# Moving the low-part split of the FFN token tiles from the Vector engine to GpSimd, with deeper tile prefetch and matching epilogues

A Trainium2 kernel in raw Bass, reviewed for correctness before it was run.

## The reference

~~~python
import numpy as np
import jax
import jax.numpy as jnp
def _softmax(x, axis=-1):
    return jax.nn.softmax(x, axis=axis)
def _gelu(x):
    return jax.nn.gelu(x, approximate=True)
def _silu(x):
    return jax.nn.silu(x)
def _sigmoid(x):
    return jax.nn.sigmoid(x)
def _layernorm(x, axis=-1, eps=1e-05):
    m = jnp.mean(x, axis=axis, keepdims=True)
    v = jnp.var(x, axis=axis, keepdims=True)
    return (x - m) / jnp.sqrt(v + eps)
def _scatter_add(tgt, idx, src, axis=0):
    return tgt.at[idx].add(src)
def _segment_sum(src, seg, n):
    return jax.ops.segment_sum(src, seg, n)
kernel_name = 'mk_xattn_ffn_d1_seqx_r4_75c39f'
def setup_inputs(seed: int=0):
    np.random.seed(seed)
    _w = jnp.asarray
    def _rec_inputs():
        import jax
        import jax.numpy as jnp
        _rk = jax.random.key(seed)
        x = -0.000125 + 0.9999 * jax.random.normal(jax.random.fold_in(_rk, 1), (8, 256, 512), jnp.float32)
        _lenS = 256 - jax.random.randint(jax.random.fold_in(_rk, 7), (8,), 0, max(1, 256 // 4) + 1, jnp.int32)
        _lenS2 = 256 - jax.random.randint(jax.random.fold_in(_rk, 8), (8,), 0, max(1, 256 // 4) + 1, jnp.int32)
        _ctx_2048P = jax.random.normal(jax.random.fold_in(_rk, 11), (8, 16, 512), jnp.float32)
        _ctx_2048c = jax.random.dirichlet(jax.random.fold_in(_rk, 511), 0.3 * jnp.ones((16,), jnp.float32), (8, 256))
        _ctx_2048t = jnp.einsum('bsk,bkd->bsd', _ctx_2048c, _ctx_2048P)
        _ctx_2048t = _ctx_2048t * jax.lax.rsqrt(jnp.mean(jnp.square(_ctx_2048t)) + 1e-12) * 0.953939
        ctx_2048 = -1.52775e-05 + 0.999936 * (_ctx_2048t + 0.3 * jax.random.normal(jax.random.fold_in(_rk, 611), (8, 256, 512), jnp.float32))
        return (x, ctx_2048)
    x, ctx_2048 = _rec_inputs()
    def _L0_xattn_setup():
        import jax, jax.numpy as jnp
        import numpy as np
        B, DIM1, DIM2, LATENT, T = (16, 256, 256, 128, 512)
        LN_EPS = 1e-05
        key = jax.random.key(seed)
        ks = jax.random.split(key, 8)
        def xavier(k, shape):
            fan_out, fan_in = shape
            std = float(np.sqrt(2.0 / (fan_in + fan_out)))
            return jax.random.normal(k, shape, dtype=jnp.float32) * std
        return {'input1': jax.random.normal(ks[0], (B, DIM1, T), dtype=jnp.float32), 'input2': jax.random.normal(ks[1], (B, DIM2, T), dtype=jnp.float32), 'theta_w': xavier(ks[2], (LATENT, DIM2)), 'theta_b': jnp.zeros((LATENT,), jnp.float32), 'phi_w': xavier(ks[3], (LATENT, DIM1)), 'phi_b': jnp.zeros((LATENT,), jnp.float32), 'g_w': xavier(ks[4], (LATENT, DIM1)), 'g_b': jnp.zeros((LATENT,), jnp.float32), 'ln_gamma': jnp.ones((LATENT, T), jnp.float32), 'ln_beta': jnp.zeros((LATENT, T), jnp.float32), 'out_w': xavier(ks[5], (DIM2, LATENT)), 'out_b': jnp.zeros((DIM2,), jnp.float32)}
    _L0_xattn_all = _L0_xattn_setup()
    _L0_xattn_in = {k: v for k, v in _L0_xattn_all.items() if k in ('theta_w', 'theta_b', 'phi_w', 'phi_b', 'g_w', 'g_b', 'ln_gamma', 'ln_beta', 'out_w', 'out_b')}
    del _L0_xattn_all
    def _L0_ffn_setup():
        import jax, jax.numpy as jnp
        import numpy as np
        TOP_K = 8
        NORM_TOPK_PROB = True
        key = jax.random.key(seed)
        k1, k2, k3, k4, k5 = jax.random.split(key, 5)
        B, S, H, E, I = (2, 512, 512, 32, 192)
        scale = 0.02
        return {'x': jax.random.normal(k1, (B, S, H), dtype=jnp.float32), 'gate_w': jax.random.normal(k2, (E, H), dtype=jnp.float32) * scale, 'w_gate': jax.random.normal(k3, (E, H, I), dtype=jnp.float32) * scale, 'w_up': jax.random.normal(k4, (E, H, I), dtype=jnp.float32) * scale, 'w_down': jax.random.normal(k5, (E, I, H), dtype=jnp.float32) * scale}
    _L0_ffn_all = _L0_ffn_setup()
    _L0_ffn_in = {k: v for k, v in _L0_ffn_all.items() if k in ('gate_w', 'w_gate', 'w_up', 'w_down')}
    del _L0_ffn_all
    return {'x': x, 'ctx_2048': ctx_2048, 'L0_xattn_theta_w': _L0_xattn_in['theta_w'], 'L0_xattn_theta_b': _L0_xattn_in['theta_b'], 'L0_xattn_phi_w': _L0_xattn_in['phi_w'], 'L0_xattn_phi_b': _L0_xattn_in['phi_b'], 'L0_xattn_g_w': _L0_xattn_in['g_w'], 'L0_xattn_g_b': _L0_xattn_in['g_b'], 'L0_xattn_ln_gamma': _L0_xattn_in['ln_gamma'], 'L0_xattn_ln_beta': _L0_xattn_in['ln_beta'], 'L0_xattn_out_w': _L0_xattn_in['out_w'], 'L0_xattn_out_b': _L0_xattn_in['out_b'], 'L0_ffn_gate_w': _L0_ffn_in['gate_w'], 'L0_ffn_w_gate': _L0_ffn_in['w_gate'], 'L0_ffn_w_up': _L0_ffn_in['w_up'], 'L0_ffn_w_down': _L0_ffn_in['w_down']}
def reference(x, ctx_2048, L0_xattn_theta_w, L0_xattn_theta_b, L0_xattn_phi_w, L0_xattn_phi_b, L0_xattn_g_w, L0_xattn_g_b, L0_xattn_ln_gamma, L0_xattn_ln_beta, L0_xattn_out_w, L0_xattn_out_b, L0_ffn_gate_w, L0_ffn_w_gate, L0_ffn_w_up, L0_ffn_w_down):
    import jax
    import jax.numpy as jnp
    def _L0_xattn_ref(input1, input2, theta_w, theta_b, phi_w, phi_b, g_w, g_b, ln_gamma, ln_beta, out_w, out_b):
        import jax, jax.numpy as jnp
        import numpy as np
        B, DIM1, DIM2, LATENT, T = (16, 256, 256, 128, 512)
        LN_EPS = 1e-05
        theta_x = jnp.einsum('ld,bdt->btl', theta_w, input2) + theta_b
        phi_x = jnp.einsum('ld,bdt->blt', phi_w, input1) + phi_b[:, None]
        scores = jnp.einsum('btl,bls->bts', theta_x, phi_x)
        p = jax.nn.softmax(scores, axis=-1)
        g_x = jnp.einsum('ld,bdt->btl', g_w, input1) + g_b
        t_x = jnp.einsum('bts,bsl->blt', p, g_x)
        mu = jnp.mean(t_x, axis=(1, 2), keepdims=True)
        var = jnp.var(t_x, axis=(1, 2), keepdims=True)
        h = (t_x - mu) * jax.lax.rsqrt(var + LN_EPS) * ln_gamma + ln_beta
        h = jax.nn.relu(h)
        w_t = jnp.einsum('ol,blt->bot', out_w, h) + out_b[None, :, None]
        return w_t + input2
    def _L0_ffn_ref(x, gate_w, w_gate, w_up, w_down):
        import jax, jax.numpy as jnp
        import numpy as np
        TOP_K = 8
        NORM_TOPK_PROB = True
        B, S, H = x.shape
        E = gate_w.shape[0]
        xt = x.reshape(-1, H)
        T = xt.shape[0]
        router_logits = xt @ gate_w.T
        routing_weights = jax.nn.softmax(router_logits.astype(jnp.float32), axis=-1)
        top_w, top_idx = jax.lax.top_k(routing_weights, TOP_K)
        rows = jnp.arange(T)[:, None]
        full_w = jnp.zeros_like(routing_weights).at[rows, top_idx].set(top_w)
        if NORM_TOPK_PROB:
            denom = jnp.clip(full_w.sum(axis=-1, keepdims=True), 1e-09, None)
            full_w = full_w / denom
        full_w = full_w.astype(x.dtype)
        g = jax.nn.silu(jnp.einsum('th,ehi->eti', xt, w_gate))
        u = jnp.einsum('th,ehi->eti', xt, w_up)
        y = jnp.einsum('eti,eih->eth', g * u, w_down)
        out = jnp.einsum('eth,te->th', y, full_w)
        return out.reshape(B, S, H)
    x = x + _L0_xattn_ref(_layernorm(x, axis=-1), ctx_2048, L0_xattn_theta_w, L0_xattn_theta_b, L0_xattn_phi_w, L0_xattn_phi_b, L0_xattn_g_w, L0_xattn_g_b, L0_xattn_ln_gamma, L0_xattn_ln_beta, L0_xattn_out_w, L0_xattn_out_b)
    x = x + _L0_ffn_ref(_layernorm(x, axis=-1), L0_ffn_gate_w, L0_ffn_w_gate, L0_ffn_w_up, L0_ffn_w_down)
    return x
_drawn_inputs = setup_inputs
def setup_inputs(seed=0):
    import zlib
    import numpy as np
    out = dict(_drawn_inputs(seed))
    spreads = {'L0_xattn_theta_b': (0.0, 0.1),
     'L0_xattn_phi_b': (0.0, 2.0),
     'L0_xattn_g_b': (0.0, 0.1),
     'L0_xattn_ln_gamma': (1.0, 0.2),
     'L0_xattn_ln_beta': (0.0, 0.1),
     'L0_xattn_out_b': (0.0, 0.8)}
    factors = {'L0_ffn_gate_w': 8.0, 'L0_ffn_w_gate': 7.726, 'L0_ffn_w_up': 7.581, 'L0_ffn_w_down': 7.555}
    for name, (base, spread) in spreads.items():
        noise = np.random.default_rng([zlib.crc32(name.encode()), seed]).standard_normal(out[name].shape)
        drawn = base * np.exp(spread * noise) if base else spread * noise
        out[name] = jnp.asarray(drawn.astype(out[name].dtype))
    for name, factor in factors.items():
        out[name] = (out[name] * factor).astype(out[name].dtype)
    return out
~~~

## The kernel before

This version passed the check below.

Parts that the change does not touch are left out, as marked.

~~~python
from contextlib import ExitStack
import concourse.bass as bass
from concourse import mybir
F32 = mybir.dt.float32
ALU = mybir.AluOpType
ACT = mybir.ActivationFunctionType
AX_X = mybir.AxisListType.X
P = 128
EPS = 1e-5
TOPK = 8
LOWEST = -3.0e38
F32R = mybir.dt.float32r
BF16 = mybir.dt.bfloat16
I32 = mybir.dt.int32
def build(nc, x, ctx2, theta_w, theta_b, phi_w, phi_b, g_w, g_b, gamma, beta, out_w, out_b,
          gate_w, w_gate_up, w_down, out):
    NB, D, T = x.shape
    L = theta_w.shape[0]
    E, HC, _, I = w_gate_up.shape
    H, I = HC * P, I // 2
    U = D // P
    NG = NB * U
    TC = T // P
    I2 = I - P
    VARH_AFTER = 2
    WARM, WARM_OUT, WARM_FIRST = 20, 10, 28
    FILL = 3, 2
    LATE = 6
    RAW_AFTER = 2
    assert L == P and H == T
    TOK = NB * D
    REGION = P + TOK
    NT = TOK * TOPK // P + E
    RW = H + E + 1
    LEAST = TOK * TOPK // P
    SLOTS = 8
    G = 32
    LOADS = HC + 1
    assert TOPK == SLOTS and G * HC == P
    NTX = NT + SLOTS
    SPARE = E * REGION
    WCOLS = HC * 2 * I + 2 * H
    GU_END, DA_END = HC * 2 * I, HC * 2 * I + H
# ... lines 44 to 46 left out
    with ExitStack() as es:
        def sb(name, shape, dt=F32):
            return es.enter_context(nc.sbuf_tensor(name, shape, dt))
        def sem(name):
            return es.enter_context(nc.semaphore(name))
        bank = [es.enter_context(nc.psum_tensor(f"bank{i}", [P, 512], F32)) for i in range(8)]
        THETA, PHI, GPROJ, ATT = 4, 5, 6, 7
        OUTP = (PHI, THETA)
        x_all = sb("x_all", [P, NG, T])
        ctx_all = sb("ctx_all", [P, NG, T])
        xnTb = sb("xnTb", [P, U, HC, P])
        token_no = sb("token_no", [P, NG], I32)
        ident = sb("ident", [P, P])
        mean_mat = sb("mean_mat", [P, P])
        projT = sb("projT", [P, 3, U, L])
        outT = sb("outT", [P, D])
        gateT = sb("gateT", [P, HC, E])
        th_b = sb("th_b", [P, 1])
        ph_b = sb("ph_b", [P, 1])
# ... lines 66 to 86 left out
        y_sb = ctx_all[:, 0:4, :]
        xg = x_all[:, 0:SLOTS, :]
        xb = x_all[:, SLOTS:SLOTS + 2, :]
        xw = x_all[:, SLOTS + 2, 0:SLOTS * (E + 1)].rearrange("p (s w) -> p s w", s=SLOTS)
        sil = probT[:, 0:2, 0:I]
        act = probT[:, 2:4, 0:I]
# ... lines 93 to 162 left out
        first_tile = sb("first_tile", [1, NTX], I32)
        tile_token = sb("tile_token", [P, SLOTS], I32)
        w_raw = sb("w_raw", [P, 2, WCOLS])
        w_hi = sb("w_hi", [P, 2, WCOLS], F32R)
        w_lo = sb("w_lo", [P, 2, WCOLS], F32R)
        xT_hi = sb("xT_hi", [P, 2, H], F32R)
        xT_lo = sb("xT_lo", [P, 2, H], F32R)
        aA_hi = sb("aA_hi", [P, 2, P], F32R)
        aA_lo = sb("aA_lo", [P, 2, P], F32R)
        aB = sb("aB", [P, 2, P], F32R)
        x_sorted = nc.dram_tensor("x_sorted", [SPARE + P, RW], F32, kind="Internal").ap()
# ... lines 174 to 183 left out
        turn_cmp_ready turns_ready row_f_ready rows_ready split_found tables_ready
        gate_up_hi gate_up_ready down_hi down_ready xT_ready xT_hi_ready xT_lo_ready gu_done sil_ready act_ready
        actT_done aT_hi_ready aT_lo_ready y_done y_evac dve_passed pool_passed act_passed sp_passed""".split()
        S = {n: sem(n) for n in names}
        xg_loaded = [sem(f"xg_loaded{i}") for i in range(SLOTS)]
        last_scattered = [sem(f"last_scattered{k}") for k in range(TOPK)]
        added = [sem(f"added{i}") for i in range(4)]
# ... lines 191 to 201 left out
        def run_steps(eng, step):
# ... lines 203 to 210 left out
            step(NB + 1, True, False, False, False, False)
        def run_tiles(eng, step):
            turns = load_turns(eng)
            for k in range(SLOTS):
                step(0, k)
            with eng.Fori(1, NT // SLOTS) as eight:
                with eng.If(2 * eight < turns):
                    for k in range(4):
                        step(eight, k)
                with eng.If(2 * eight + 1 < turns):
                    for k in range(4, SLOTS):
                        step(eight, k)
            return turns
        def quarter(eight, k):
            return 2 * eight + k // 4
        def is_before(eight, k, first):
            return type(eight) is int and SLOTS * eight + k < first
        def load_turns(eng):
            return eng.value_load(n_turns[0:1, 0:1], min_val=LEAST // 4, max_val=NT // 4)
        def load_last_turn(eng):
            return eng.value_load(n_turns[0:1, 1:2], min_val=LEAST // 4 - 1, max_val=NT // 4 - 1)
        def wait_added(eng, passed):
# ... lines 233 to 243 left out
        def load_raw(eng, e, s):
            eng.dma_start(w_raw[:, s, 0:GU_END].rearrange("p (c i) -> p c i", c=HC),
                          w_gate_up[bass.ds(e, 1), :, :, :].rearrange("a c p i -> p (a c) i")).then_inc(S["raw_loaded"], 16)
            eng.dma_start(w_raw[:, s, GU_END:WCOLS].rearrange("p (c h) -> p c h", h=H),
                          w_down[bass.ds(e, 1), :, :, :].rearrange("a c p h -> p (a c) h")).then_inc(S["raw_loaded"], 16)
        @block.sync
        def _(sp):
# ... lines 251 to 277 left out
                sp.wait_ge(S["down_ready"], e - 1)
                sp.wait_ge(S["raw_loaded"], 32 * e)
                load_raw(sp, e, e % 2)
            with sp.Fori(NB - 4, NB - 2) as b:
                store_rows(b)
            load_early(2)
            with sp.Fori(NB - 2, NB) as b:
                store_rows(b)
            load_early(3)
            sp.dma_start(out[TOK:TOK + P, :], zero_rows).then_inc(S["rows_stored"], 16)
            sp.wait_ge(S["pad_zeroed"], 32)
            sp.wait_ge(S["rows_ready"], 1)
            sp.wait_ge(S["rows_stored"], 16 * (NB + 1))
            for u in range(U):
                sp.wait_ge(S[f"scattered{u}"], 16 * (TOPK * (NB - 1) - LATE * u))
            row_reg = sp.alloc_register("x_row")
            def load_tile(eight, k):
                n, i = divmod(k, SLOTS)
                sp.reg_load(row_reg, x_row[0:1, bass.ds(SLOTS * eight + k, 1)])
                row = sp.snap(row_reg, min_val=0, max_val=SPARE)
                if is_before(eight, k, TOPK):
                    sp.wait_ge(last_scattered[TOPK - 1 - k], 16 * (U + (TOPK - 1 - k < LATE)))
                else:
                    sp.wait_ge(S["act_ready"], SLOTS * (eight + n - 1) + i + 1)
                rows = x_sorted[bass.ds(row, P), :]
                for g in range(HC):
                    sp.dma_start(xg[G * g:G * g + G, i, :].rearrange("t (b f) -> t b f", b=HC),
                                 rows[:, g * P:(g + 1) * P].rearrange("(b t) f -> t b f", t=G)).then_inc(xg_loaded[i], 16)
                sp.dma_start(xw[:, i, :], rows[:, H:RW]).then_inc(xg_loaded[i], 16)
            for k in range(SLOTS + 2):
                load_tile(0, k)
            sp.wait_ge(S["tables_ready"], 1)
            turns = load_turns(sp)
            with sp.Fori(1, NT // SLOTS) as eight:
                with sp.If(2 * eight < turns):
                    for k in range(2, 6):
                        load_tile(eight, k)
                with sp.If(2 * eight + 1 < turns):
                    for k in range(6, 10):
                        load_tile(eight, k)
            wait_added(sp, "sp_passed")
        @block.gpsimd
        def _(pool):
            pool.memset(ident[:], 0.0).then_inc(S["const_zero"], 1)
            pool.memset(mean_mat[:], 1.0 / P).then_inc(S["const_ready"], 1)
            pool.memset(eps[:], EPS).then_inc(S["const_ready"], 1)
            pool.wait_ge(S["const_zero"], 1)
            pool.affine_select(out=ident[:], in_=ident[:], compare_op=ALU.not_equal, fill=1.0, base=0,
                               pattern=[[-1, P]], channel_multiplier=1).then_inc(S["const_ready"], 1)
            pool.memset(ones_b[:], 1.0).then_inc(S["const_ready"], 1)
            pool.memset(mask_sum[:], 0.0).then_inc(S["const_ready"], 1)
            pool.memset(zero_b[:], 0.0).then_inc(S["const_ready"], 1)
            pool.memset(dve_needs[:, 0:1, :], 0)
            pool.memset(pad_rows[:], 0.0).then_inc(S["const_zero"], 1)
            pool.iota(token_no[:], [[P, NG]], base=0, channel_multiplier=1).then_inc(S["consts_i"], 1)
            pool.wait_ge(S["const_zero"], 2)
            pool.iota(pad_rows[:, RW - 1:RW].bitcast(I32), [[0, 1]], base=TOK, channel_multiplier=1).then_inc(S["const_ready"], 1)
            pool.iota(rowbase_i[:], [[REGION, E]], base=P, channel_multiplier=0).then_inc(S["consts_i"], 1)
            pool.iota(tile_no_i[:], [[1, NTX]], base=0, channel_multiplier=0).then_inc(S["consts_i"], 1)
            pool.wait_ge(S["const_ready"], 7)
            pool.wait_ge(S["consts_i"], 3)
            pool.affine_select(out=tri[:], in_=ones_b[:], compare_op=ALU.is_gt, fill=0.0, base=0,
                               pattern=[[1, P]], channel_multiplier=-1).then_inc(S["consts_f"], 1)
            pool.affine_select(out=tri_incl[:], in_=ones_b[0:E, 0:E], compare_op=ALU.is_ge, fill=0.0, base=0,
                               pattern=[[1, E]], channel_multiplier=-1).then_inc(S["consts_f"], 1)
            pool.tensor_copy(rowbase[:], rowbase_i[:]).then_inc(S["consts_f"], 1)
            pool.tensor_copy(tile_no[:], tile_no_i[:]).then_inc(S["consts_f"], 1)
            def scatter_column(rows, to, u, k, done):
                pool.indirect_dma_start(out=x_sorted, out_offset=bass.IndirectOffsetOnAxis(ap=to[:, u, k:k + 1], axis=0),
                                        in_=rows[:, u, :], in_offset=None).then_inc(done, 16)
            def scatter(b, u, lo, hi):
                if lo == 0:
                    wait_apart(pool, "pool_passed", (S[f"slots_ready{u}"], b + 1), (S[f"xn2_kept{u}"], b + 1))
                for k in range(lo, hi):
                    scatter_column(xn2_kept, slots, u, k, S[f"scattered{u}"])
            def step(b, old, prev, cur, nxt, nxt2):
                if old:
                    scatter(b - 2, 0, 0, TOPK)
                    scatter(b - 2, 1, 0, TOPK)
            with pool.Fori(2, NB - 2) as b:
                step(b, True, True, True, True, True)
            step(NB - 2, True, True, True, True, False)
            step(NB - 1, True, True, True, False, False)
            scatter(NB - 2, 0, 0, TOPK)
            wait_apart(pool, "pool_passed", (S["slots_ready1"], NB - 1), (S["xn2_kept1"], NB - 1))
            for k in reversed(range(LATE, TOPK)):
                scatter_column(xn2_kept, slots, 1, k, S["scattered1"])
            for k in reversed(range(TOPK)):
                if k < LATE:
                    scatter_column(xn2_kept, slots, 1, k, last_scattered[k])
                for u in range(U):
                    if k == TOPK - 1:
                        wait_apart(pool, "pool_passed", (S[f"slots_ready{u}"], NB), (S[f"xn2_kept{u}"], NB))
                    scatter_column(last_rows, last_slots, u, k, last_scattered[k])
            pool.wait_ge(S["tables_ready"], 1)
            pool.wait_ge(S["rows_stored"], 16 * (NB + 1))
            first_reg = pool.alloc_register("first")
            def add_tile(eight, k):
                j, i = SLOTS * eight + k, k % 4
                pool.reg_load(first_reg, first_tile[0:1, bass.ds(j, 1)])
                with pool.If(pool.snap(first_reg, min_val=0, max_val=1) > 0):
                    wait_apart(pool, "pool_passed", *((added[n], 16 * quarter(eight, k) + 16 * (n < i)) for n in range(4)))
                wait_apart(pool, "pool_passed", (S["y_evac"], j + 1))
                pool.indirect_dma_start(out=out, out_offset=bass.IndirectOffsetOnAxis(ap=tile_token[:, k:k + 1], axis=0),
                                        in_=y_sb[:, i, :], in_offset=None, compute_op=ALU.add).then_inc(added[i], 16)
            run_tiles(pool, add_tile)
        @block.scalar
        def _(act_e):
            act_e.dma_start(raw_proj[:, 0, :], theta_w).then_inc(S["proj_loaded"], 16)
            act_e.dma_start(raw_proj[:, 1, :], phi_w).then_inc(S["proj_loaded"], 16)
            act_e.dma_start(raw_proj[:, 2, :], g_w).then_inc(S["proj_loaded"], 16)
            act_e.dma_start(raw_out, out_w.rearrange("(u p) l -> p u l", p=P)).then_inc(S["outw_loaded"], 16)
            act_e.dma_start(raw_gate, gate_w).then_inc(S["gatew_loaded"], 16)
            act_e.dma_start(th_b[:], theta_b.rearrange("(l a) -> l a", a=1)).then_inc(S["vec_loaded"], 16)
            act_e.dma_start(ph_b[:], phi_b.rearrange("(l a) -> l a", a=1)).then_inc(S["vec_loaded"], 16)
            act_e.dma_start(gb_row[:], g_b.rearrange("(a l) -> a l", a=1).to_broadcast([P, L])).then_inc(S["vec_loaded"], 16)
            with nc.allow_non_contiguous_dma(reason="256 biases, once"):
                act_e.dma_start(o_b[:], out_b.rearrange("(u p) -> p u", p=P)).then_inc(S["vec_loaded"], 16)
            act_e.dma_start(gam[:], gamma).then_inc(S["vec_loaded"], 16)
            act_e.dma_start(bet[:], beta).then_inc(S["vec_loaded"], 16)
            act_e.wait_ge(S["const_ready"], 7)
            act_e.preload_act_table_set("natural_log_exp_and_others")
            act_e.activation(act_table[:, 0:1], eps[:], ACT.Exp)
            act_e.wait_ge(S["vec_loaded"], 16 * 6)
            def evac_theta(b):
                act_e.wait_ge(S["theta_done"], b + 1)
                act_e.activation(thX[:], bank[THETA][:], ACT.Identity, bias=th_b[:]).then_inc(S["theta_ready"], 1)
            def guess_rstd(n, lo, hi, *ready):
                for name, count in ready:
                    act_e.wait_ge(S[name], count)
                act_e.activation(ln12[:, lo:hi], var12[:, lo:hi], ACT.Ln).then_inc(S["ln_done"], 1)
                act_e.wait_ge(S["ln_done"], n)
                act_e.activation(guess12[:, lo:hi], ln12[:, lo:hi], ACT.Exp, scale=-0.5).then_inc(S["guess_ready"], 1)
            def guess_rstdh(n):
                act_e.wait_ge(S["varh_ready"], n)
# ... lines 413 to 425 left out
            def step(b, old, prev, cur, nxt, nxt2):
# ... lines 427 to 467 left out
                if prev:
                    for u in range(U):
                        act_e.wait_ge(S["xnT_done"], U * b - U + u + 1)
                        wait(act_e, "logits_done", U * b - U)
                        act_e.activation(xnTb[:, u, :, :], bank[2 + u][:].rearrange("p (c t) -> p c t", c=HC), ACT.Copy).then_inc(S["xnT_ready"], 1)
                    if not old:
                        split_gate_up_hi(1, 1)
# ... lines 475 to 487 left out
            def load_coming_raw(regs):
                e, h = split_at(act_e, regs)
                with act_e.If(e > 1):
                    with act_e.If(e < E - 2):
                        wait_apart(act_e, "act_passed", (S["gate_up_ready"], e + 1), (S["down_ready"], e + 1), (S["raw_loaded"], 32 * e + 64))
                        act_e.reg_alu(coming_reg, regs[1], 2, ALU.add)
                        load_raw(act_e, act_e.snap(coming_reg, min_val=0, max_val=E - 1), h)
            def xT_hi_part(j, s):
                act_e.wait_ge(S["xT_ready"], j + 1)
                act_e.activation(xT_hi[:, s, :], xb[:, s, :], ACT.Copy).then_inc(S["xT_hi_ready"], 1)
            def split_act_hi(j, o):
                act_e.wait_ge(S["actT_done"], j + 1)
                act_e.activation(aA_hi[:, o, :], bank[4 + o][:, 0:P], ACT.Copy)
                act_e.activation(aB[0:I2, o, :], bank[4 + o][0:I2, P:2 * P], ACT.Copy).then_inc(S["aT_hi_ready"], 1)
            def evac_y(j, i, used):
                act_e.wait_ge(S["y_done"], j + 1)
                if used is not None:
                    act_e.wait_ge(added[i], used)
                act_e.activation(y_sb[:, i, :], bank[6 + i % 2][:], ACT.Copy).then_inc(S["y_evac"], 1)
            def ffn(eight, k):
                j = SLOTS * eight + k
                s, o = k % 2, 1 - k % 2
                act_e.reg_load([split_reg[k % 4][0], split_reg[k % 4][2]], act_needs[0:1, bass.ds(j, 1), :].rearrange("p a b -> p (a b)"))
                act_e.wait_ge(S["gu_done"], j + 1)
                act_e.activation(sil[:, s, :], bank[2 + s][:, 0:I], ACT.Silu).then_inc(S["sil_ready"], 1)
                xT_hi_part(j + 2, s)
                if not is_before(eight, k, 1):
                    split_act_hi(j - 1, o)
                if not is_before(eight, k, 2):
                    evac_y(j - 2, (k - 2) % 4, None if is_before(eight, k, 6) else 16 * quarter(eight, k - 6) + 16)
                if not is_before(eight, k, RAW_AFTER):
                    load_coming_raw(split_reg[(k - RAW_AFTER) % 4])
                if not is_before(eight, k, 1):
                    e, h = split_at(act_e, split_reg[(k - 1) % 4])
                    with act_e.If(e > 0):
                        split_down_hi(e, h)
                e, h = split_at(act_e, split_reg[k % 4])
                with act_e.If(e > 0):
                    split_gate_up_hi(e, h)
            for k in range(2):
                xT_hi_part(k, k)
            act_e.wait_ge(S["tables_ready"], 1)
            run_tiles(act_e, ffn)
            last = load_last_turn(act_e)
            split_act_hi(4 * last + 3, 1)
            evac_y(4 * last + 2, 2, 16 * last)
            evac_y(4 * last + 3, 3, 16 * last)
            act_e.wait_ge(S["raw_loaded"], 32 * E)
        @block.vector
        def _(dve):
            def keep_weights():
                for k in range(3):
                    dve.wait_ge(S["wT_done"], k + 1)
                    dve.tensor_copy(projT[:, k, :, :], bank[k][:, 0:U * L].rearrange("p (u l) -> p u l", u=U)).then_inc(S["wT_ready"], 1)
                dve.wait_ge(S["wT_done"], 5)
                dve.tensor_copy(outT[:], bank[3][:, 0:D]).then_inc(S["wT_ready"], 1)
                dve.tensor_copy(gateT[:], bank[4][:, 0:HC * E].rearrange("p (c e) -> p c e", c=HC)).then_inc(S["wT_ready"], 1)
                dve.wait_ge(S["consts_f"], 4)
            def rows_of(tensor, g):
                return tensor[:, bass.ds(g, 1), :].rearrange("p a t -> p (a t)")
            def row_stats(b):
                wait_apart(dve, "dve_passed", (S["batch_loaded"], 32 * b + 32))
                for u in range(U):
                    m = dve.bn_stats(bn1[:, u, :], rows_of(x_all, U * b + u))
                m.then_inc(S["bn1_done"], 1)
                wait_apart(dve, "dve_passed", (S["bn1_done"], b + 1))
                for u in range(U):
                    m = dve.bn_aggr(mv1[:, u, :], bn1[:, u, :])
                m.then_inc(S["mv1_ready"], 1)
                dve.wait_ge(S["mv1_ready"], b + 1)
                dve.tensor_scalar(var1, mv1[:, :, 1], EPS, None, ALU.add).then_inc(S["var1_ready"], 1)
            def make_slots(b, u):
                rows, to = (last_rows, last_slots) if is_last(b) else (xn2_kept, slots)
                if not is_last(b):
                    wait(dve, f"scattered{u}", 16 * TOPK * b)
# ... lines 563 to 581 left out
            def normalise_input(b):
                dve.wait_ge(S["rstd_ready"], b + 1)
                wait(dve, "g_done", b)
                for u in range(U):
                    m = dve.tensor_scalar(xn1[:, u, :], rows_of(x_all, U * b + u),
                                          mv1[:, u, 0:1], rstd1[:, u:u + 1], ALU.subtract, ALU.mult)
                m.then_inc(S["xn1_ready"], 1)
            def output_variance(b):
                dve.wait_ge(S["mm2_done"], b)
                dve.tensor_scalar(varh[:], bank[GPROJ][:, 0:1], EPS, None, ALU.add).then_inc(S["varh_ready"], 1)
            def normalise_output(b):
                dve.wait_ge(S["mu_ready"], b)
                dve.scalar_tensor_tensor(hA[:], bank[ATT][:], mu[:], gam[:], ALU.subtract, ALU.mult).then_inc(S["hA_ready"], 1)
                refine_rstdh(b)
                dve.wait_ge(S["hA_ready"], b)
# ... lines 597 to 599 left out
            def split_down_lo(e, h):
                wait_apart(dve, "dve_passed", (S["down_hi"], e + 1))
                dve.tensor_tensor(split_cols(w_lo, h, GU_END, WCOLS), split_cols(w_raw, h, GU_END, WCOLS),
                                  split_cols(w_hi, h, GU_END, WCOLS).bitcast(F32), ALU.subtract).then_inc(S["down_ready"], 1)
            def split_gate_up_lo(e, h):
                wait_apart(dve, "dve_passed", (S["gate_up_hi"], e + 1))
                dve.tensor_tensor(split_cols(w_lo, h, 0, GU_END), split_cols(w_raw, h, 0, GU_END),
                                  split_cols(w_hi, h, 0, GU_END).bitcast(F32), ALU.subtract).then_inc(S["gate_up_ready"], 1)
            def step(b, old, prev, cur, nxt, nxt2):
                if nxt and not cur:
# ... lines 610 to 687 left out
                if prev:
                    dve.wait_ge(S["rstd_ready"], b + 3)
                    for u in range(U):
                        wait(dve, f"xn2_kept{u}", b - 1)
                        dve.tensor_scalar(xn2[:, u, :], rows_of(x_all, U * b - U + u), mv2[:, u, 0:1], rstd2[:, u:u + 1],
                                          ALU.subtract, ALU.mult).then_inc(S["xn2_ready"], 1)
                if cur:
                    wait_apart(dve, "dve_passed", (S["pv_done"], b + 1))
# ... lines 696 to 704 left out
                if cur:
# ... lines 706 to 708 left out
                    dve.wait_ge(S["mu_ready"], b + 1)
                    dve.tensor_tensor(dmu[:], mvO[:, 0:1], mu[:], ALU.subtract).then_inc(S["dmu_ready"], 1)
                    dve.wait_ge(S["dmu_ready"], b + 1)
                    dve.scalar_tensor_tensor(vO[:], dmu[:], dmu[:], mvO[:, 1:2], ALU.mult, ALU.add).then_inc(S["v_ready"], 1)
                if nxt2:
                    normalise_input(b + 2)
                if prev:
# ... lines 716 to 721 left out
                    wait(dve, "ez_ready", b - 1)
                    dve.tensor_tensor(zl[:], lg, top8[:, :, 0:1].to_broadcast([P, U, E]), ALU.subtract).then_inc(S["zl_ready"], 1)
                    for u in range(U):
                        m = dve.match_replace(repl[:, u, :], top8[:, u, :], lg[:, u, :], LOWEST)
# ... lines 726 to 737 left out
            dve.wait_ge(S["n_tile_ready"], 1)
            dve.scalar_tensor_tensor(n_pad[:], n_tile[:], float(P), n_col[:], ALU.mult, ALU.subtract)
            dve.wait_ge(S["cum_done"], 1)
            dve.tensor_copy(cum_col[:], bank[2][0:E, 0:1]).then_inc(S["cum_ready"], 1)
            dve.wait_ge(S["cum_ready"], 1)
            dve.tensor_tensor(cum_before[:], cum_col[:], n_tile[:], ALU.subtract).then_inc(S["cum_ready"], 1)
            dve.tensor_scalar(past[:], tile_no[:], cum_col[:], None, ALU.is_ge).then_inc(S["past_ready"], 1)
            dve.wait_ge(S["cum_ready"], 2)
            dve.tensor_scalar(begun[:], tile_no[:], cum_before[:], None, ALU.is_ge).then_inc(S["past_ready"], 1)
            dve.wait_ge(S["past_ready"], 2)
            dve.tensor_tensor(owned[:], begun[:], past[:], ALU.subtract).then_inc(S["past_ready"], 1)
            dve.tensor_copy(cum_all[:], bank[3][0:1, 0:E]).then_inc(S["cum_ready"], 1)
            dve.wait_ge(S["cum_ready"], 3)
# ... lines 751 to 758 left out
            dve.tensor_scalar(owner_row, bank[4][0:1, 0:NTX], float(REGION), float(P), ALU.mult, ALU.add).then_inc(S["owner_ready"], 1)
            dve.tensor_tensor(tile_in, tile_no[0:1, :], bank[5][0:1, 0:NTX], ALU.subtract).then_inc(S["owner_ready"], 1)
            dve.wait_ge(S["owner_ready"], 3)
            dve.tensor_scalar(expert_of[:], owner, float(E - 1), None, ALU.min).then_inc(S["owner_ready"], 1)
            dve.scalar_tensor_tensor(row_f, tile_in, float(P), owner_row, ALU.mult, ALU.add).then_inc(S["row_f_ready"], 1)
            dve.wait_ge(S["row_f_ready"], 1)
            dve.tensor_tensor(row_f, row_f, bank[7][0:1, 0:NTX], ALU.subtract).then_inc(S["row_f_ready"], 1)
            dve.wait_ge(S["owner_ready"], 4)
            dve.wait_ge(S["row_f_ready"], 2)
            dve.tensor_scalar(x_row[:], row_f, float(SPARE), None, ALU.min).then_inc(S["rows_ready"], 1)
            dve.tensor_scalar(tile_needs[:, :, 0], owner, float(E - 1), 1.0, ALU.min, ALU.add)
            dve.tensor_scalar(tile_needs[:, :, 1], expert_of[:], 1, None, ALU.bitwise_and).then_inc(S["rows_ready"], 1)
            dve.tensor_scalar(is_middle, owner, 1.0, None, ALU.is_ge).then_inc(S["split_found"], 1)
            dve.tensor_scalar(is_first, tile_in, 0.0, None, ALU.is_equal).then_inc(S["split_found"], 1)
            dve.wait_ge(S["split_found"], 2)
            dve.scalar_tensor_tensor(first_tile[:], owner, float(E), is_first, ALU.is_ge, ALU.max)
            dve.tensor_tensor(is_first, is_first, is_middle, ALU.mult).then_inc(S["split_found"], 1)
            dve.wait_ge(S["split_found"], 3)
            dve.tensor_scalar(is_middle, owner, float(E - 1), None, ALU.is_lt).then_inc(S["split_found"], 1)
            dve.wait_ge(S["split_found"], 4)
            dve.tensor_tensor(is_first, is_first, is_middle, ALU.mult).then_inc(S["split_found"], 1)
            dve.wait_ge(S["split_found"], 5)
            dve.scalar_tensor_tensor(next_f, owner, 1.0, is_first, ALU.add, ALU.mult).then_inc(S["split_found"], 1)
            dve.wait_ge(S["split_found"], 6)
            dve.tensor_copy(next_expert[:], next_f).then_inc(S["split_found"], 1)
            dve.tensor_copy(act_needs[:, :, 0], next_f)
            dve.tensor_copy(dve_needs[:, 1:NTX, 1], next_f[:, 0:NTX - 1])
            dve.tensor_copy(dve_needs[:, :, 0], expert_of[:])
            dve.wait_ge(S["split_found"], 7)
            dve.tensor_scalar(dve_needs[:, 1:NTX, 2], next_expert[:, 0:NTX - 1], 1, None, ALU.bitwise_and)
            dve.tensor_scalar(act_needs[:, :, 1], next_expert[:], 1, None, ALU.bitwise_and).then_inc(S["tables_ready"], 1)
            def transpose_x(eight, k):
                n, i = divmod(k, SLOTS)
                if not is_before(eight, k, 2):
                    dve.wait_ge(S["xT_lo_ready"], SLOTS * eight + k - 1)
                dve.wait_ge(xg_loaded[i], 16 * LOADS * (eight + n + 1))
                dve.transpose(xb[:, i % 2, :].rearrange("p (c b t) -> p b c t", c=HC, b=HC), xg[:, i, :]).then_inc(S["xT_ready"], 1)
            def xT_lo_part(j, s):
                dve.wait_ge(S["xT_hi_ready"], j + 1)
                dve.tensor_tensor(xT_lo[:, s, :], xb[:, s, :], xT_hi[:, s, :].bitcast(F32), ALU.subtract).then_inc(S["xT_lo_ready"], 1)
            split_reg = split_registers(dve)
            expert_reg = dve.alloc_register("expert")
            def split_act_lo(j, o):
                dve.wait_ge(S["aT_hi_ready"], j + 1)
                dve.tensor_tensor(aA_lo[:, o, :], bank[4 + o][:, 0:P], aA_hi[:, o, :].bitcast(F32), ALU.subtract)
                dve.tensor_tensor(aB[I2:2 * I2, o, :], bank[4 + o][0:I2, P:2 * P], aB[0:I2, o, :].bitcast(F32), ALU.subtract).then_inc(S["aT_lo_ready"], 1)
            def ffn(eight, k):
                j = SLOTS * eight + k
                s, o = k % 2, 1 - k % 2
                transpose_x(eight, k + 2)
                dve.reg_load([expert_reg, split_reg[o][0], split_reg[o][2]], dve_needs[0:1, bass.ds(j, 1), :].rearrange("p a b -> p (a b)"))
                e = dve.snap(expert_reg, min_val=0, max_val=E - 1)
                if not is_before(eight, k, 1):
                    split_e, split_h = split_at(dve, split_reg[s])
                    with dve.If(split_e > 0):
                        split_down_lo(split_e, split_h)
                split_e, split_h = split_at(dve, split_reg[o])
                with dve.If(split_e > 0):
                    split_gate_up_lo(split_e, split_h)
                if not is_before(eight, k, SLOTS):
                    dve.wait_ge(added[k % 4], 16 * (quarter(eight, k) - 1))
                dve.tensor_copy(tile_token[:, k:k + 1], xw[:, k, E:E + 1].bitcast(I32))
                dve.wait_ge(S["sil_ready"], j + 1)
                dve.scalar_tensor_tensor(act[:, s, :], sil[:, s, :], xw[:, k, bass.ds(e, 1)], bank[2 + s][:, I:2 * I],
                                         ALU.mult, ALU.mult).then_inc(S["act_ready"], 1)
                xT_lo_part(j + 2, s)
                if not is_before(eight, k, 1):
                    split_act_lo(j - 1, o)
            transpose_x(0, 0)
            xT_lo_part(0, 0)
            transpose_x(0, 1)
            xT_lo_part(1, 1)
            dve.wait_ge(S["tables_ready"], 1)
            run_tiles(dve, ffn)
            split_act_lo(4 * load_last_turn(dve) + 3, 1)
        @block.tensor
        def _(pe):
            pe.wait_ge(S["const_ready"], 7)
            for _ in range(12):
                pe.matmul(bank[7][:, 0:P], ident[:], mean_mat[:], start=True, stop=True)
            pe.wait_ge(S["consts_f"], 4)
            pe.wait_ge(S["proj_loaded"], 48)
            for k in range(3):
                for u in range(U):
                    m = pe.transpose(bank[k][:, u * L:(u + 1) * L], raw_proj[:, k, u * P:(u + 1) * P], ident[:])
                m.then_inc(S["wT_done"], 1)
            pe.wait_ge(S["outw_loaded"], 16)
            for u in range(U):
                m = pe.transpose(bank[3][:, u * P:(u + 1) * P], raw_out[:, u, :], ident[:])
            m.then_inc(S["wT_done"], 1)
            pe.wait_ge(S["gatew_loaded"], 16)
            for c in range(HC):
                m = pe.transpose(bank[4][:, c * E:(c + 1) * E], raw_gate[:, c * P:(c + 1) * P], ident[0:E, 0:E])
            m.then_inc(S["wT_done"], 1)
            pe.wait_ge(S["wT_ready"], 5)
            def keep_clock(n):
                for _ in range(n):
                    pe.matmul(bank[GPROJ][:, T // 2:T], w_hi[:, 0, 0:P], w_hi[:, 0, 0:T // 2], start=True, stop=True)
            def fill(n):
                for _ in range(n):
                    pe.matmul(bank[0][:], zero_b[:, 0:P], zero_b[:], start=True, stop=True)
            def theta(b):
                pe.wait_ge(S["batch_loaded"], 32 * b + 32)
                for u in range(U):
# ... lines 863 to 865 left out
            def step(b, old, prev, cur, nxt, nxt2):
# ... lines 867 to 946 left out
                if prev:
# ... lines 948 to 951 left out
                    for u in range(U):
                        pe.wait_ge(S["xn2_ready"], U * b - U + u + 1)
                        for c in range(HC):
                            m = pe.transpose(bank[2 + u][:, c * P:(c + 1) * P], xn2[:, u, c * P:(c + 1) * P], ident[:])
                        m.then_inc(S["xnT_done"], 1)
# ... lines 957 to 961 left out
                if prev:
                    for u in range(U):
                        pe.wait_ge(S["xnT_ready"], U * b - U + u + 1)
                        for c in range(HC):
                            m = pe.matmul(bank[THETA][:, u * E:(u + 1) * E], xnTb[:, u, c, :],
                                          gateT[:, c, :], start=(c == 0), stop=(c == HC - 1))
                        m.then_inc(S["logits_done"], 1)
            run_steps(pe, step)
# ... lines 970 to 988 left out
            def down(j, i, first):
# ... lines 990 to 1003 left out
                pe.matmul(out_y, aB[:, s, :], part(w_hi, DA_END, WCOLS), start=False, stop=True).then_inc(S["y_done"], 1)
            def ffn(eight, k):
                j = SLOTS * eight + k
                s, o, i = k % 2, 1 - k % 2, k % 4
                pe.reg_load([found_reg, half_reg[i]], tile_needs[0:1, bass.ds(j, 1), :].rearrange("p a b -> p (a b)"))
# ... lines 1009 to 1012 left out
                pe.wait_ge(S["gate_up_ready"], experts)
                pe.wait_ge(S["xT_hi_ready"], begun)
                out_gu = bank[2 + s][:, 0:2 * I]
                def gate_up(w, c):
                    return w[:, bass.ds(h, 1), c * 2 * I:(c + 1) * 2 * I].rearrange("p a i -> p (a i)")
                for c in range(HC):
                    pe.matmul(out_gu, xT_hi[:, s, c * P:(c + 1) * P], gate_up(w_hi, c), start=(c == 0), stop=False)
                    pe.matmul(out_gu, xT_hi[:, s, c * P:(c + 1) * P], gate_up(w_lo, c), start=False, stop=False)
                pe.wait_ge(S["xT_lo_ready"], begun)
                for c in range(HC):
                    m = pe.matmul(out_gu, xT_lo[:, s, c * P:(c + 1) * P], gate_up(w_hi, c), start=False, stop=(c == HC - 1))
                m.then_inc(S["gu_done"], 1)
                if not is_before(eight, k, 1):
                    transpose_act(j - 1, o)
                if not is_before(eight, k, 2):
                    down(j - 2, (k - 2) % 4, is_before(eight, k, 4))
            run_tiles(pe, ffn)
            last = load_last_turn(pe)
            transpose_act(4 * last + 3, 1)
            down(4 * last + 2, 2, False)
            down(4 * last + 3, 3, False)
_INS = ['x', 'ctx_2048', 'L0_xattn_theta_w', 'L0_xattn_theta_b', 'L0_xattn_phi_w', 'L0_xattn_phi_b', 'L0_xattn_g_w', 'L0_xattn_g_b',
        'L0_xattn_ln_gamma', 'L0_xattn_ln_beta', 'L0_xattn_out_w', 'L0_xattn_out_b', 'L0_ffn_gate_w', 'w_gate_up', 'w_down']
_TOKENS, _H = 8 * 256, 512
_OUTS = [((_TOKENS + P, _H), 'float32')]
def kernel(**inputs):
# ... lines 1039 to 1045 left out
    down = inputs['L0_ffn_w_down']
    last = down[:, P:, :]
    inputs = dict(inputs,
                  w_gate_up=_np.concatenate([by_chunk(inputs['L0_ffn_w_gate']), by_chunk(inputs['L0_ffn_w_up'])], axis=3),
                  w_down=_np.stack([down[:, :P, :], _np.concatenate([last, last], axis=1)], axis=1))
    nc = _bacc.Bacc("TRN2", target_bir_lowering=False, num_devices=1)
    arrays, args = {}, []
    for name in _INS:
        a = _np.ascontiguousarray(inputs[name])
        arrays[f"in_{name}_dram"] = a
        args.append(nc.dram_tensor(f"in_{name}_dram", a.shape, _mybir.dt.from_np(a.dtype), kind="ExternalInput").ap())
    for i, (shape, dtype) in enumerate(_OUTS):
        dt = _mybir.dt.from_np(_np.dtype(dtype))
        args.append(nc.dram_tensor(f"out_{i}_dram", shape, dt, kind="ExternalOutput").ap())
# ... lines 1060 to 1064 left out
~~~

## The change

The Vector engine is the busiest engine in the expert FFN loop, so the subtraction that produces `xT_lo` moves to GpSimd, which otherwise only issues the scatter-add DMAs. GpSimd computes the low part four tiles ahead of the tile it adds to the output, and the sync engine loads token tiles four ahead instead of two. Because GpSimd's loop therefore asks for two tiles more than the other engines produce, the Scalar and Vector engines each get a short epilogue that supplies two dummy tiles.

~~~diff
--- before.py
+++ after.py
@@ -303,18 +303,18 @@
                 for g in range(HC):
                     sp.dma_start(xg[G * g:G * g + G, i, :].rearrange("t (b f) -> t b f", b=HC),
                                  rows[:, g * P:(g + 1) * P].rearrange("(b t) f -> t b f", t=G)).then_inc(xg_loaded[i], 16)
                 sp.dma_start(xw[:, i, :], rows[:, H:RW]).then_inc(xg_loaded[i], 16)
-            for k in range(SLOTS + 2):
+            for k in range(SLOTS + 4):
                 load_tile(0, k)
             sp.wait_ge(S["tables_ready"], 1)
             turns = load_turns(sp)
             with sp.Fori(1, NT // SLOTS) as eight:
                 with sp.If(2 * eight < turns):
-                    for k in range(2, 6):
+                    for k in range(4, 8):
                         load_tile(eight, k)
                 with sp.If(2 * eight + 1 < turns):
-                    for k in range(6, 10):
+                    for k in range(8, 12):
                         load_tile(eight, k)
             wait_added(sp, "sp_passed")
         @block.gpsimd
         def _(pool):
@@ -371,17 +371,25 @@
                     scatter_column(last_rows, last_slots, u, k, last_scattered[k])
             pool.wait_ge(S["tables_ready"], 1)
             pool.wait_ge(S["rows_stored"], 16 * (NB + 1))
             first_reg = pool.alloc_register("first")
+            def xT_lo_part(j, s):
+                pool.wait_ge(S["xT_hi_ready"], j + 1)
+                pool.tensor_tensor(xT_lo[:, s, :], xb[:, s, :], xT_hi[:, s, :].bitcast(F32), ALU.subtract).then_inc(S["xT_lo_ready"], 1)
             def add_tile(eight, k):
                 j, i = SLOTS * eight + k, k % 4
                 pool.reg_load(first_reg, first_tile[0:1, bass.ds(j, 1)])
                 with pool.If(pool.snap(first_reg, min_val=0, max_val=1) > 0):
                     wait_apart(pool, "pool_passed", *((added[n], 16 * quarter(eight, k) + 16 * (n < i)) for n in range(4)))
                 wait_apart(pool, "pool_passed", (S["y_evac"], j + 1))
                 pool.indirect_dma_start(out=out, out_offset=bass.IndirectOffsetOnAxis(ap=tile_token[:, k:k + 1], axis=0),
                                         in_=y_sb[:, i, :], in_offset=None, compute_op=ALU.add).then_inc(added[i], 16)
-            run_tiles(pool, add_tile)
+            def ffn(eight, k):
+                xT_lo_part(SLOTS * eight + k + 4, k % 2)
+                add_tile(eight, k)
+            for k in range(4):
+                xT_lo_part(k, k % 2)
+            run_tiles(pool, ffn)
         @block.scalar
         def _(act_e):
             act_e.dma_start(raw_proj[:, 0, :], theta_w).then_inc(S["proj_loaded"], 16)
             act_e.dma_start(raw_proj[:, 1, :], phi_w).then_inc(S["proj_loaded"], 16)
@@ -529,8 +537,10 @@
             act_e.wait_ge(S["tables_ready"], 1)
             run_tiles(act_e, ffn)
             last = load_last_turn(act_e)
             split_act_hi(4 * last + 3, 1)
+            for k in range(2):
+                xT_hi_part(4 * last + 6 + k, k)
             evac_y(4 * last + 2, 2, 16 * last)
             evac_y(4 * last + 3, 3, 16 * last)
             act_e.wait_ge(S["raw_loaded"], 32 * E)
         @block.vector
@@ -792,11 +802,8 @@
                 if not is_before(eight, k, 2):
                     dve.wait_ge(S["xT_lo_ready"], SLOTS * eight + k - 1)
                 dve.wait_ge(xg_loaded[i], 16 * LOADS * (eight + n + 1))
                 dve.transpose(xb[:, i % 2, :].rearrange("p (c b t) -> p b c t", c=HC, b=HC), xg[:, i, :]).then_inc(S["xT_ready"], 1)
-            def xT_lo_part(j, s):
-                dve.wait_ge(S["xT_hi_ready"], j + 1)
-                dve.tensor_tensor(xT_lo[:, s, :], xb[:, s, :], xT_hi[:, s, :].bitcast(F32), ALU.subtract).then_inc(S["xT_lo_ready"], 1)
             split_reg = split_registers(dve)
             expert_reg = dve.alloc_register("expert")
             def split_act_lo(j, o):
                 dve.wait_ge(S["aT_hi_ready"], j + 1)
@@ -820,18 +827,21 @@
                 dve.tensor_copy(tile_token[:, k:k + 1], xw[:, k, E:E + 1].bitcast(I32))
                 dve.wait_ge(S["sil_ready"], j + 1)
                 dve.scalar_tensor_tensor(act[:, s, :], sil[:, s, :], xw[:, k, bass.ds(e, 1)], bank[2 + s][:, I:2 * I],
                                          ALU.mult, ALU.mult).then_inc(S["act_ready"], 1)
-                xT_lo_part(j + 2, s)
                 if not is_before(eight, k, 1):
                     split_act_lo(j - 1, o)
             transpose_x(0, 0)
-            xT_lo_part(0, 0)
             transpose_x(0, 1)
-            xT_lo_part(1, 1)
             dve.wait_ge(S["tables_ready"], 1)
             run_tiles(dve, ffn)
-            split_act_lo(4 * load_last_turn(dve) + 3, 1)
+            last = load_last_turn(dve)
+            split_act_lo(4 * last + 3, 1)
+            dve.wait_ge(S["xT_lo_ready"], 4 * last + 6)
+            for i in range(SLOTS):
+                dve.wait_ge(xg_loaded[i], 16 * LOADS * ((4 * last + 7 + SLOTS - i) // SLOTS))
+            for k in range(2):
+                dve.transpose(xb[:, k, :].rearrange("p (c b t) -> p b c t", c=HC, b=HC), xg[:, k, :]).then_inc(S["xT_ready"], 1)
         @block.tensor
         def _(pe):
             pe.wait_ge(S["const_ready"], 7)
             for _ in range(12):
~~~

## The check

The check is the build for the chip, then a run in the instruction-level simulator with its race detector on. The run must end, and the outputs must be finite and agree with the reference within bounds. The ways it can end:

A. it passes
B. a data race: two accesses to the same memory (SBUF, PSUM or DRAM) that nothing orders, a PSUM bank conflict among them
C. a semaphore race: a wait that different increments can meet, or an increment or clear that is not ordered with a wait and can change what the wait sees
D. deadlock or hang: instructions wait on each other for ever, whether the build finds the cycle, the simulator stops, or the run times out
E. NaN or inf turns up in an output or on the way
F. wrong values: finite, but they differ from the reference by more than the check allows
G. a read of memory that was never written or still holds another tile's data, or an access out of bounds
H. the build refuses the kernel: no space, an operand or instruction that the hardware rules do not allow, or a check of the builder such as low-precision accumulation
I. the chip stops the program with an error

## The review, before the run

Let `last` be the last quarter. The real tiles are 0 to 4·last+3, with `last` between 31 and 39.

**Counts at the end.**
- GpSimd makes low parts 0–3 first and then j+4 per step, so it reaches tile 4·last+7.
- ScalarE makes 0, 1, then j+2 (up to 4·last+5), then `xT_hi_part(4 * last + 6 + k, k)`. It also reaches 4·last+7.
- VectorE transposes 0, 1, then j+2, then two more, so `xT_ready` reaches 4·last+8.
- SP loads 0–11, then k = 4..7 or 8..11 per quarter, so it reaches 4·last+7 for either parity. The highest index is 163, inside `x_row`'s 168. Surplus tiles clamp to the zeroed `SPARE` rows.

All four counts agree.

**`xb` (VectorE writes; ScalarE and GpSimd read).** Transpose j waits `xT_lo_ready` ≥ j−1, so low part j−2 has finished, and that low part waited for high part j−2. The epilogue waits 4·last+6, which covers both halves. GpSimd's read follows the transpose through `xT_ready`, ScalarE and `xT_hi_ready`.

**`xT_hi` (ScalarE writes; PE and GpSimd read).** High part j waits for transpose j, which waited for low part j−2. In the loop ScalarE has already waited `gu_done` for tile j−2, so PE is finished too. The dummy tiles come after the waits for the last two real tiles.

**`xT_lo` (GpSimd writes; PE reads).** Low part j waits `xT_hi_ready` ≥ j+1. High part j was issued after `gu_done` for tile j−2, whose increment is on the last `xT_lo` matmul. The write-after-read is ordered although VectorE no longer does it.

**`xg` and `xw` slots.** A load of tile t waits `act_ready` ≥ t−7. That covers VectorE's transpose, token copy and weight read of tile t−8. Tiles 8–11 of the prologue wait `act_ready` 1–4, and VectorE reaches those steps using tiles 2–5, already loaded.

The dummy transposes read slots 0 and 1, not the slots of tiles 4·last+6 and +7. Only finite, landed data matters there, because PE never reads the result. The wait `16 * LOADS * ((4 * last + 7 + SLOTS - i) // SLOTS)` equals the exact number of tiles loaded into slot i. For last = 31 (tiles 0–131), slots 0–3 get 17 and slots 4–7 get 16. No load remains in flight.

**Deadlock.** GpSimd is now inside the critical loop.
- Low part t sits after add t−5, which needs `y_evac` for t−5.
- That comes from ScalarE step t−3, which needs PE step t−3 and VectorE steps up to t−3.
- VectorE step t waits on low part t, so every dependence goes backward.
- The `added` wait in VectorE step t concerns tile t−8, already issued.
- Prologue: low parts 2 and 3 need ScalarE steps 0 and 1, which need only low parts 0 and 1. `tables_ready` is raised before the first transpose.
- Epilogue: ScalarE's high part 4·last+6 waits for VectorE, which waits for `split_act_lo` (fed by ScalarE's earlier `split_act_hi`) and low part 4·last+5. GpSimd makes that in step 4·last+1 after add 4·last, whose evacuation is in ScalarE step 4·last+2. The chain closes.

**Semaphores.** `xT_lo_ready` has one producer, GpSimd, in order. `xT_ready` stays with VectorE and `xT_hi_ready` with ScalarE. Each `xg_loaded[i]` has one tile in flight at a time.

**Engine rules and numerics.** All three operands are in SBUF, as the Trainium skill's "GPSIMD Engine Reference" requires by giving GpSimd no PSUM access. Each core works elementwise on its own partitions, so the cross-core stale-read hazard does not arise. The subtraction and the F32R output dtype are unchanged.

**Least trusted.** The register-valued `//` in VectorE's epilogue and the GpSimd `tensor_tensor` writing F32R have no precedent in the code shown, so a build refusal is the main remaining doubt. Shared-port contention with VectorE costs only time.

Chances: A 81%, B 4%, C 2%, D 4%, E 1%, F 1%, G 1%, H 5%, I 1%.

Forecast: A

## The result

The version passed the check. It also gave the right result on a Trainium2 chip.

## An earlier try

An earlier version of this change deadlocked:

~~~text
DeadlockException: Deadlock detected!
simulate(): machine quiescent with 9 timeline(s) still parked — deadlock:
  core 0 I-1595: parked on SemWait { wait: SyncWait { sync_type: semaphore, id: 204, ant_name: Some("xT_hi_ready"), wait_mode: sem_ge_reg, wait_value: None, wait_reg: Some("Pool_tmp_1592") }, receive_overhead_ns: 35 }
  core 0 I-3788: parked on SemWait { wait: SyncWait { sync_type: semaphore, id: 203, ant_name: Some("xT_ready"), wait_mode: sem_ge_reg, wait_value: None, wait_reg: Some("Activation_tmp_3785") }, receive_overhead_ns: 8 }
  core 0 I-3790: parked on DeviceAcquire { device: Engine { engine: Activation, component: WAIT_STAGE }, role: OTHER, parts: DeviceParts { mask: 65535, mode: 0 } }
  core 0 I-5830: parked on SemWait { wait: SyncWait { sync_type: semaphore, id: 210, ant_name: Some("aT_hi_ready"), wait_mode: sem_ge_reg, wait_value: None, wait_reg: Some("DVE_tmp_5827") }, receive_overhead_ns: 7 }
  core 0 I-5831: parked on DeviceAcquire { device: Engine { engine: DVE, component: WAIT_STAGE }, role: OTHER, parts: DeviceParts { mask: 65535, mode: 0 } }
[cut]
~~~

From that version to this one:

~~~diff
--- before.py
+++ after.py
@@ -531,21 +531,21 @@
                         split_down_hi(e, h)
                 e, h = split_at(act_e, split_reg[k % 4])
                 with act_e.If(e > 0):
                     split_gate_up_hi(e, h)
             for k in range(2):
                 xT_hi_part(k, k)
             act_e.wait_ge(S["tables_ready"], 1)
             run_tiles(act_e, ffn)
             last = load_last_turn(act_e)
+            split_act_hi(4 * last + 3, 1)
             for k in range(2):
                 xT_hi_part(4 * last + 6 + k, k)
-            split_act_hi(4 * last + 3, 1)
             evac_y(4 * last + 2, 2, 16 * last)
             evac_y(4 * last + 3, 3, 16 * last)
             act_e.wait_ge(S["raw_loaded"], 32 * E)
         @block.vector
         def _(dve):
             def keep_weights():
                 for k in range(3):
                     dve.wait_ge(S["wT_done"], k + 1)
                     dve.tensor_copy(projT[:, k, :, :], bank[k][:, 0:U * L].rearrange("p (u l) -> p u l", u=U)).then_inc(S["wT_ready"], 1)
~~~

## Which parts matter

Each of these was run through the same check:

- the change without its part at lines 375 to 383 (from `def add_tile(eight, k):`) of the kernel before: deadlocked ("DeadlockException: Deadlock detected! / simulate(): machine quiescent with 15 timeline(s) still parked — deadlock: /   core 0 I-1215: parked on SemWait { wait: SyncWait { sync_type: semaphore, id: 213, ant_name: Some("y_evac"), wait_mode: sem_ge_imm, wait_value: Some(1), wait_reg: None }, receive_overhead_ns: 8 }")
- the change without its part at lines 796 to 798 (from `def xT_lo_part(j, s):`) of the kernel before: passed the check

## Why

`last` lies between 31 and 39 (`LEAST // 4 - 1`, `NT // 4 - 1`), and the real tiles are 0 to 4·last+3.

**The tail order, decided by the earlier try.** GpSimd step t makes low part t+4 before it adds tile t. Steps 4·last+2 and 4·last+3 therefore need high parts 4·last+6 and 4·last+7, which only the epilogues supply.

In the earlier try, ScalarE's code ran `xT_hi_part(4 * last + 6 + k, k)` first and `split_act_hi(4 * last + 3, 1)` after it. VectorE's code runs `split_act_lo(4 * last + 3, 1)` first and its two extra transposes after it.

ScalarE's first high part waits `xT_ready` ≥ 4·last+7, which is the first extra transpose. That transpose sits behind `split_act_lo`, which waits `aT_hi_ready` ≥ 4·last+4. The increment for that count is in `split_act_hi`, behind ScalarE's own wait. The cycle is closed.

The report fits: Activation is parked on `xT_ready`, DVE on `aT_hi_ready` and Pool on `xT_hi_ready`. The only edit shown after it puts `split_act_hi` ahead of the high parts, and that version passes.

**The producer.** The run without the GpSimd part deadlocked with Pool parked on `y_evac` ≥ 1. VectorE no longer increments `xT_lo_ready`, so PE's first `pe.wait_ge(S["xT_lo_ready"], begun)` is never met and no output tile is evacuated. Leaving VectorE's old `def xT_lo_part` in place still passed, because nothing calls it.

**The loop.** GpSimd is now a producer inside the tile loop.
- VectorE step t waits `xT_lo_ready` ≥ t+1, so it needs low part t.
- GpSimd makes low part t in step t−4, after adding tile t−5.
- That add needs `evac_y(t-5)`, which is in ScalarE step t−3.
- `evac_y` of tile m, in ScalarE step m+2, waits for the add of tile m−4. GpSimd issues it after low part m, whose high part comes from ScalarE step m−2.

Both chains end at an earlier step than the one they start from.

**Buffer reuse.** GpSimd overwrites an `xT_lo` half for tile j after `pool.wait_ge(S["xT_hi_ready"], j + 1)`. ScalarE makes that high part after `gu_done` for tile j−2, or, for the epilogue's two tiles, after `gu_done` for the last real tile. That increment is on the last matmul that reads `xT_lo`, so the write follows the read although the writer has moved to another engine.

For `xb` and `xT_hi`, `dve.wait_ge(S["xT_lo_ready"], 4 * last + 6)` says that low parts up to 4·last+5 are done, which ends GpSimd's reads of both halves (PE's reads of `xT_hi` are covered by ScalarE's `gu_done` waits). A count one lower would leave half 1 possibly still being read by GpSimd (not run).

**The loads.** SP loads tiles 0 to 11, then 4q+4 to 4q+7 for each quarter q from 2 on, ending at 4·last+7. A load of tile t, from tile 8 on, waits `act_ready` ≥ t−7, which is VectorE's step t−8. The extra transposes read slots 0 and 1. They first wait, for each slot i, on `(4 * last + 7 + SLOTS - i) // SLOTS` loads, exactly the number issued to it. PE never uses the dummy results, so which tile they hold does not matter.

**Not settled.** No run isolates the reuse of `xT_lo`, the epilogue count of `xT_lo_ready` or the slot waits; those rest on reading. Which value of `last` the runs took is not shown, so the other values and parities rest on the counting. Whether the move saves time is not shown.

## On a chip

This version also gave the right result on a Trainium2 chip, so little is left open for these inputs. The Trainium skill's page "SBUF — State Buffer" says that a VectorE instruction with two SBUF inputs and a GpSimd instruction that reads SBUF exclude each other on the shared ports. That blocks rather than corrupts, so its cost in time is the open point, and no timing is shown.

## The review in hindsight

The forecast was right. The step that decided it is in the epilogue chain: "fed by ScalarE's earlier `split_act_hi`". The review placed ScalarE's `split_act_hi` before the dummy high parts and VectorE's `split_act_lo` before the dummy transposes, and then followed the waits back to GpSimd step 4·last+1. The earlier try had exactly that ScalarE order reversed and hung.

Counting the last index on all four engines (4·last+7) also closed the starvation that GpSimd's deeper lookahead could have caused. The doubt that the review named as least trusted, a build refusal over the register-valued `//` or the F32R output on GpSimd, is closed by the pass.

## What to carry to other kernels

When a stage moves to another engine with a deeper lookahead, count the last index that each engine consumes and produces, and give each starved consumer its extra items in an epilogue. Then write the epilogues of all the engines side by side in code order and follow each wait: here matching counts were not enough, and moving one call on one engine was the difference between a hang and a pass. Find again which semaphore orders each buffer's reuse once its writer is on a different engine.
